# A change to a kernel

A Trainium2 kernel in raw Bass. Each change is traced through the code before it is run; then its result is given, and at the end why.

## The inputs

From the reference program:

~~~python
kernel_name = 'mk_macaron_d2_jaxref_r4_a1a2ec'
~~~

The reference program's inputs, by name, type and shape:

~~~text
L0_attn_x: float32 [8, 512, 256]
L0_attn_Wv: float32 [256, 256]
L0_attn_Wk: float32 [256, 256]
L0_attn_bk: float32 [256]
L0_attn_Wq: float32 [256, 256]
L0_attn_bq: float32 [256]
L0_attn_Wo: float32 [256, 256]
L0_ffn_w_gate: float32 [704, 256]
L0_ffn_w_up: float32 [704, 256]
L0_ffn_w_down: float32 [256, 704]
L1_attn_wq: float32 [256, 256]
L1_attn_aq: float32 [16, 256]
L1_attn_bq: float32 [256, 16]
L1_attn_wk: float32 [256, 256]
L1_attn_ak: float32 [16, 256]
L1_attn_bk: float32 [256, 16]
L1_attn_wv: float32 [256, 256]
L1_attn_av: float32 [16, 256]
L1_attn_bv: float32 [256, 16]
L1_attn_wo: float32 [256, 256]
L1_attn_ao: float32 [16, 256]
L1_attn_bo: float32 [256, 16]
L1_ffn_gamma_x: float32 [256]
L1_ffn_gamma_slot: float32 [256]
L1_ffn_slot_embeds: float32 [8, 128, 256]
L1_ffn_w1: float32 [256, 1024]
L1_ffn_w2: float32 [1024, 256]
~~~

## The kernel

This version passes the check below. Parts that the changes do not touch are left out, as marked.

~~~python
from contextlib import ExitStack
import numpy as np
import concourse.bass as bass
from concourse import mybir
B, T, D, P = 8, 512, 256, 128
NT = T // P
F, FC = 704, 6
FH = F // 2
NS, HID = 1024, 1024
NH, HD = 16, 16
VN = 2 * HD + 1
GROUP = (4, 2, 1, 1)
# ... lines 13 to 24 stand in the diff
PACE = {"f0": 45.0, "a0": 46.0, "a1": 110.0, "f1": 110.0}
LAST = {"f0": 62.0, "a0": 45.0, "a1": 145.0, "f1": 150.0}
# ... lines 27 to 47 left out
def at_a0(b):
    return AT["a0", b]
# ... lines 50 to 73 left out
W_SPLIT = {k: i + 1 for i, k in enumerate(("q", "k", "v", "o", "w1", "w2"))}
# ... lines 75 to 77 left out
def shape_constants():
# ... lines 79 to 88 stand in the diff
    for h in range(2):
# ... lines 90 to 100 left out
    def wait_ge(self, name, value):
        if value <= 0:
            return
        if self.notes is not None:
            self.notes.append(("wait", name, value))
        elif self.seen.get(name, 0) < value:
            self.eng.wait_ge(self.sems[name], value)
            self.seen[name] = value
    def tick(self):
        self.own += 1
        return self.own
# ... lines 112 to 119 left out
    def after(self, i, name, value):
        if self.q.notes is not None:
            self.q.notes.append(("after", i, name, value))
        self.free[i] = (name, value)
# ... lines 124 to 129 left out
    def then_inc(self, sem, by=1):
        self.notes[-1][3:5] = [self.names[id(sem)], by]
# ... lines 132 to 144 left out
    def activation(self, out, src, func, scale=1.0, bias=0.0, accum_out=None):
        plain = func in (mybir.ActivationFunctionType.Copy, mybir.ActivationFunctionType.Relu)
        return self.note((150 if accum_out is None else 330) + self.each(out, 0.853), None if plain else func)
    def tensor_copy(self, out, src):
        return self.vec(out, 0.75)
    def tensor_tensor(self, out, l, r, op):
        return self.note(630) if op == mybir.AluOpType.pow else self.vec(out)
    def tensor_scalar(self, out, *args):
        return self.note(150 + self.each(out, 3.75)) if self.kind == "pool" else self.vec(out, 0.55)
    def scalar_tensor_tensor(self, out, *args):
        return self.vec(out)
# ... lines 156 to 165 left out
    def dma_start(self, out, src, **kw):
        return self.note(60)
# ... lines 168 to 279 left out
def chain(stage, n):
    for i in range(n):
        yield from stage(i)
def bc(ap, n):
    return ap.unsqueeze(len(ap.shape)).broadcast_to(list(ap.shape) + [n])
# ... lines 285 to 291 stand in the diff
        def sb(name, shape, dt, st=ctx):
# ... lines 293 to 306 stand in the diff
                "a1_s2", "a1_ex", "a1_ph", "a1_pl", "a1_av", "a1_ri", "a1_c0", "a1_ca", "a1_c", "a1_cT", "a1_ch",
# ... lines 308 to 313 left out
        cst = sb("cst", [P, C_ALL], f32)
# ... lines 315 to 320 stand in the diff
        w1a = {n: [sb(f"a1w{n}{m}", [P, 2, D], f16) for m in "hl"] for n in "qkvo"}
        se = [sb(f"f1se{n}", [P, 2, NS], f16) for n in "hl"]
        w1 = [sb(f"f1w1{n}", [P, 2, HID], f16) for n in "hl"]
        w2 = [sb(f"f1w2{n}", [P, 8, D], f16) for n in "hl"]
        ln = {}
# ... lines 326 to 335 left out
        stA, stB, stC, stD = ExitStack(), ExitStack(), ExitStack(), ExitStack()
        a1 = {"xh": sb("a1xh", [P, 2, D], f32, stC), "xT": sb("a1xT", [P, 2, 2, T], f16, stC), "st": sb("a1st", [P, 2, 2, T], f16, stC),
              "Q": sb("a1Q", [P, 8, T], f16, stC), "K": sb("a1K", [P, 8, T], f16, stC), "V": sb("a1V", [P, 2, NT, NH, VN], f16, stC),
              "PT": sb("a1PT", [P, 2, 2, T], f32, stC), "pr": sb("a1pr", [P, 2, 2, 2, T], f16, stC),
              "nm": sb("a1nm", [P, 2, 8, NT], f32, stC),
              "mh": sb("a1mh", [P, 8, NT], f16, stC), "mt": sb("a1mt", [P, 2, 2, 4 * NT], f32, stC), "mr": sb("a1mr", [64, 2, P], f16, stC),
              "ri": sb("a1ri", [P, 2, 8], f32, stC), "c": sb("a1c", [P, 2, P], f32, stC), "cT": sb("a1cT", [P, 2, 2, T], f16, stC)}
# ... lines 343 to 345 left out
        f0 = {"xh": sb("f0xh", [P, 2, D], f32, stA), "Yx": sb("f0Yx", [P, 2 * D], f32, stA), "Mx": sb("f0Mx", [P, 2 * D], f32, stA),
              "scx": sb("f0scx", [P, 2, 2 * D // 16], f32, stA), "xT": sb("f0xT", [P, 2, 2, 2, 2 * P], f16, stA),
              "h": sb("f0h", [P, 3, F], f32, stA), "Y": sb("f0Y", [P, 2, FC * P], f32, stA), "M": sb("f0M", [P, 2, F], f32, stA),
              "sc": sb("f0sc", [P, 2, 2, F // 16], f32, stA), "hT": sb("f0hT", [P, 2, 2, FC * P], f16, stA),
              "gap": sb("f0gap", [P, 704], f32, stA)}
        w0 = {n: [sb(f"a0w{n}{m}", [P, 2, D], f16, stB) for m in "hl"] for n in "qkvo"}
# ... lines 352 to 358 stand in the diff
        wide = sb("wraw", [P, 4096], f32, stB)
# ... lines 360 to 367 left out
        xn = sb("f1xn", [P, NT, D], f32, stD)
# ... lines 369 to 379 left out
        wY = f0["h"][:, :, :].rearrange("p i n -> p (i n)")
        wM = f0["Y"][:, :, :].rearrange("p i n -> p (i n)")
# ... lines 382 to 385 left out
        gslot = wst[:, 256:512]
# ... lines 387 to 389 left out
        psum = ctx.enter_context(nc.psum_tensor("psum", [P, 8, 512], f32))
# ... lines 391 to 417 left out
        def sync(e, q, banks):
# ... lines 419 to 427 left out
            def weights():
# ... lines 429 to 441 left out
                for i, nm in enumerate(("L0_attn_bq", "L0_attn_bk")):
                    e.dma_start(bias0[:, i, :], a[nm].rearrange("(k p) -> p k", p=P),
# ... lines 444 to 453 stand in the diff
                e.dma_start(raw_se.rearrange("p (j d) -> p j d", d=D),
                            a["L1_ffn_slot_embeds"].rearrange("e t d -> (e t) d").rearrange("(j p) d -> p j d", p=P)).then_inc(s["w_dma2"], 16)
# ... lines 456 to 487 left out
        def tensor(e, q, banks):
# ... lines 489 to 491 left out
            def three(out, lh, ll, rh, rl, start, stop):
                e.matmul(out, lh, rh, start=start, stop=False)
                e.matmul(out, lh, rl, start=False, stop=False)
                return e.matmul(out, ll, rh, start=False, stop=stop)
# ... lines 496 to 636 left out
            def a0_blocks(b):
                S = at_a0(b)
                xT, kf, kT, qT = a0["xT"], a0["kf"], a0["kT"], a0["qT"]
                for n in range(NT):
# ... lines 641 to 650 left out
                    if n < NT - 1:
# ... lines 652 to 654 left out
                            ins = tr(v[:, D + c * P:D + (c + 1) * P], kf[:, c, ns])
# ... lines 656 to 662 stand in the diff
                    v = bank(5)[:, 0:P]
                    for c in range(2):
                        ins = three(v, kT[:, 0, c, ns], kT[:, 1, c, ns], qT[:, 0, c, ns], qT[:, 1, c, ns], c == 0, c == 1)
                    ins.then_inc(s["a0_a"])
                    banks.after(5, "a0_af", i + 1)
# ... lines 668 to 681 stand in the diff
                    ins.then_inc(s["a0_y"])
                    banks.after(6, "a0_yl", i + 1)
                    if n < NT - 1:
                        yield N + 6.2
                        q.wait_ge("a0_nl", 3 * b + n + 1)
                        kn = a0["kn"][:, n % 2, :, :]
# ... lines 688 to 694 stand in the diff
                S = at_a0(b)
# ... lines 696 to 746 left out
            def a1_first(b):
                S = at_a1(b)
                for c in range(2):
                    for g, (t, j0, n) in enumerate(A1_GROUPS):
# ... lines 751 to 754 left out
                        W = (t + 1) * P
# ... lines 756 to 775 left out
            def a1_second(b):
                S = at_a1(b)
                for c in range(2):
                    for g, (t, j0, n) in enumerate(A1_GROUPS):
                        yield S + a1_s2_at(c, g)
                        q.wait_ge(f"a1_m{c}", 64 * (b + 1))
                        W = (t + 1) * P
# ... lines 783 to 795 left out
            def a1_values(b):
                S = at_a1(b)
                for c in range(2):
                    for g, (t, j0, n) in enumerate(A1_GROUPS):
# ... lines 800 to 805 left out
                        W = (t + 1) * P
                        slot = ((2 * b + c) * NG + g) % 2
                        for i in range(n):
                            for odd in range(2):
                                h = 2 * (j0 + i) + odd
                                for kb in range(t + 1):
                                    for m in range(2):
                                        ins = e.matmul(cv[:, h, :], a1["pr"][:, slot, m, odd, i * W + kb * P:i * W + (kb + 1) * P],
# ... lines 814 to 820 stand in the diff
# ... lines 821 to 837 left out
            def f1_front(j):
# ... lines 839 to 845 stand in the diff
                        ins = tr(v[:, t * P:(t + 1) * P], xn[:, t, k * P:(k + 1) * P])
# ... lines 847 to 979 left out
            return [weights(),
                  *[chain(z, 2 * B) for z in (f0_tokens, f0_gate, f0_down)],
# ... lines 982 to 995 stand in the diff
                    q.wait_ge("w_T", g + 1)
# ... lines 997 to 999 left out
                    else:
                        src, dst = halves(key, psum[:, g % 8, :])
                        e.activation(dst[0], src, ACT.Copy, scale=1.0 if key[0] == "se" else WS).then_inc(s["w_h"])
# ... lines 1003 to 1019 stand in the diff
                        q.wait_ge("f0_u", 4 * (f - 1) + 2 * tp + 2)
                    e.activation(f0["xT"][:, tp, 0, :, :], psum[:, 0, :].rearrange("p (k n) -> p k n", k=2), ACT.Copy, scale=XS).then_inc(s["f0_xh"])
            def f0_hidden(f):
                S = at_f0(f)
                for t in range(NT):
# ... lines 1025 to 1028 left out
                    q.wait_ge("f0_g", ft + 1)
                    if ft >= 3:
# ... lines 1031 to 1040 stand in the diff
                    ft = 4 * f + t
                    G = S + 10.0 + 10.0 * t
                    for p in range(2):
# ... lines 1044 to 1049 left out
                        e.activation(f0["hT"][:, t % 2, 0, cs], src, ACT.Copy, scale=HS)
# ... lines 1051 to 1056 stand in the diff
                    e.activation(a0["xT"][:, 0, k, :], psum[:, 4 + k, :], ACT.Copy).then_inc(s["a0_xh"])
# ... lines 1058 to 1064 stand in the diff
            def a0_qk(b):
                S = at_a0(b)
                for g in range(4):
# ... lines 1068 to 1075 stand in the diff
                        e.activation(a0["kT"][:, 0, c, :], a0["kf"][:, c, :], ACT.Copy, scale=QS).then_inc(s["a0_kh"])
            def a0_blocks(b):
                S = at_a0(b)
                for n in range(NT):
# ... lines 1080 to 1082 left out
                    yield N + 1.0
# ... lines 1084 to 1104 stand in the diff
                                 scale=YS / (AS * VS)).then_inc(s["a0_yh"])
                    if n < NT - 1:
                        yield N + 7.9
                        q.wait_ge("a0_S", 3 * b + n + 1)
                        e.activation(a0["Sr"][:, m, 0, :, :], a0["S"][:, :, :], ACT.Copy, scale=SS / (QS * VS)).then_inc(s["a0_Sh"])
# ... lines 1110 to 1115 stand in the diff
                                 ACT.Copy).then_inc(s["a1_xh"])
# ... lines 1117 to 1164 left out
            def f1_front(j):
                S = at_f1(j)
                for k in range(2):
                    yield S + 7.3 + 1.0 * k
# ... lines 1169 to 1175 stand in the diff
                    t, hf = divmod(n, 2)
# ... lines 1177 to 1252 left out
        def vector(e, q, banks):
            def weights():
# ... lines 1255 to 1257 left out
                e.tensor_copy(idb[:, :], cst[:, C_ID:C_ID + P]).then_inc(s["w_k"])
                for i, (key, w) in enumerate((("gate", 1280), ("up", 1280), ("tail", 512), ("down", 1408))):
# ... lines 1260 to 1266 left out
                    e.tensor_scalar(sc_, sc_, 1.0 / 6.0, 1e-12, ALU.mult, ALU.max).then_inc(s["dve"])
# ... lines 1268 to 1281 stand in the diff
                        yield 6.0
                    q.wait_ge("w_q", i + 1)
            def weight_halves():
                for g, key in enumerate(W_GROUPS):
# ... lines 1286 to 1295 left out
                    if key == ("down", 3):
                        q.wait_ge("w_l", W_L[key])
                        e.memset(wd[0][0:64, FC - 1, :], 0.0).then_inc(s["w_k"])
                        e.memset(wd[1][0:64, FC - 1, :], 0.0).then_inc(s["w_k"])
# ... lines 1300 to 1311 stand in the diff
                    e.bn_stats(wst[:, 8 * j:8 * j + 6], raw_se[:, j * D:(j + 1) * D]).then_inc(s["dve"])
# ... lines 1313 to 1321 left out
                e.tensor_tensor(mn[:, :], mn[:, :], m8[:, :, 1], ALU.add).then_inc(s["w_sq"])
# ... lines 1323 to 1332 left out
                    e.scalar_tensor_tensor(sj, sj, mn[:, j:j + 1], gslot, ALU.mult, ALU.mult).then_inc(s["w_se"])
            def normalize(c, b, up_to):
# ... lines 1335 to 1340 left out
                for t in range(NT):
# ... lines 1342 to 1351 stand in the diff
                yield S
                if f < B:
# ... lines 1354 to 1372 stand in the diff
                    e.tensor_scalar(c_, c_, 1.0 / 6.0, 1e-12, ALU.mult, ALU.max).then_inc(s["dve"])
# ... lines 1374 to 1387 stand in the diff
                    e.scalar_tensor_tensor(xT[:, 1, :, :], psum[:, 0, :].rearrange("p (k n) -> p k n", k=2), XS, xT[:, 0, :, :],
                                           ALU.mult, ALU.subtract).then_inc(s["f0_xl"])
            def f0_hidden(f):
                S = at_f0(f)
                for t in range(NT):
# ... lines 1393 to 1401 left out
                    e.scalar_tensor_tensor(h3, psum[:, 2:4, 0:FH], 1.0 / (XS * WS), h3, ALU.mult, ALU.mult).then_inc(s["f0_th"])
# ... lines 1403 to 1409 left out
                    e.tensor_scalar(c_, c_, 1.0 / 6.0, 1e-12, ALU.mult, ALU.max).then_inc(s["dve"])
# ... lines 1411 to 1428 stand in the diff
                    ft = 4 * f + t
# ... lines 1430 to 1432 left out
                    e.scalar_tensor_tensor(x, psum[:, 2, 0:D], 0.5 / (HS * WS), x, ALU.mult, ALU.add).then_inc(s["f0_xu"])
            def a0_front(b):
# ... lines 1435 to 1460 stand in the diff
                    e.scalar_tensor_tensor(a0["kT"][:, 1, c, :], a0["kf"][:, c, :], QS, a0["kT"][:, 0, c, :],
                                           ALU.mult, ALU.subtract).then_inc(s["a0_kl"])
            def a0_blocks(b):
                S = at_a0(b)
                for n in range(NT):
# ... lines 1466 to 1481 stand in the diff
                    e.scalar_tensor_tensor(yT[:, 1, :, qrows(n)], psum[:, 6, 0:D].rearrange("p (c t) -> p c t", c=2), YS / (AS * VS),
# ... lines 1483 to 1496 left out
            def a0_update(b):
                S = at_a0(b)
                for t in range(NT):
# ... lines 1500 to 1506 stand in the diff
                e.memset(a1["K"][32:64, :, :], MAXROW).then_inc(s["a1_on"])
# ... lines 1508 to 1511 left out
            def a1_front(b):
# ... lines 1513 to 1526 stand in the diff
                    e.tensor_tensor(a1["xT"][:, 1, :, ts], psum[:, 2, :].rearrange("p (k n) -> p k n", k=2), a1["xT"][:, 0, :, ts],
# ... lines 1528 to 1532 left out
                    e.scalar_tensor_tensor(a1["st"][:, i % 2, 1, :], psum[:, 2, :], (0.25, 1.0)[k] / WS,
                                           a1["st"][:, i % 2, 0, :], ALU.mult, ALU.subtract).then_inc(s["a1_sl"])
# ... lines 1535 to 1572 left out
            def a1_ctx(b):
                S = at_a1(b)
                cT = a1["cT"]
                for c in range(2):
                    for t in range(NT):
                        n = 8 * b + 4 * c + t
# ... lines 1579 to 1592 stand in the diff
                        if c == 1:
# ... lines 1594 to 1597 left out
            def f1_front(j):
# ... lines 1599 to 1626 left out
                if j == 0:
# ... lines 1628 to 1638 stand in the diff
                    e.tensor_tensor(f1xT[:, 1, k, :], psum[:, 4 + k, :], f1xT[:, 0, k, :], ALU.subtract).then_inc(s["f1_xl"])
# ... lines 1640 to 1739 left out
        def gpsimd(e, q, banks):
            def powers(c, up_to, done, n, rms=False):
                st, mv, ve, rstd = ln[c]
                q.wait_ge("w_pw", 2)
                q.wait_ge(up_to, n)
# ... lines 1745 to 1751 stand in the diff
            def a0_powers(b):
# ... lines 1753 to 1763 left out
                e.tensor_tensor(wst[:, 120:128], mn[:, :], wst[:, 112:120], ALU.pow).then_inc(s["w_pw"])
# ... lines 1765 to 1770 left out
                    e.tensor_tensor(blocks16(v), blocks16(f0["Yx"][:, :]), bc(f0["scx"][:, 0, :], 16), ALU.mult).then_inc(s["f0_xq"])
# ... lines 1772 to 1780 left out
            def f0_halves(f):
                S = at_f0(f)
                for t in range(NT):
                    ft = 4 * f + t
                    G = S + 10.0 + 10.0 * t
                    for p in range(2):
                        cs = slice(4 * P * p, 4 * P * p + (4 * P, 2 * P)[p])
                        yield G + 16.5 + 1.2 * p
# ... lines 1789 to 1805 stand in the diff
# ... lines 1806 to 1815 left out
            def f1_mlp(j):
                S = at_f1(j)
                for c in range(4):
                    for hp in range(4):
                        yield S + 50.0 + 20.0 * c + 1.6 * hp + 3.2
                        q.wait_ge("f1_hh", 16 * j + 4 * c + hp + 1)
# ... lines 1822 to 1828 stand in the diff
# ... lines 1829 to 1857 left out
~~~

## The check

Each version is built for the chip and then run in the instruction-level simulator with its race detector on. The run must end, and the outputs must be finite and agree with the reference within bounds. A version can fail by a data race, a semaphore race, a deadlock, NaN or inf, wrong values, a read of memory that it has not written, or a refusal by the build. The simulator fills memory that was never written with NaN and refuses most reads of bytes that still belong to an earlier tile.

## Change 1, to the kernel above

~~~diff
--- before.py
+++ after.py
@@ -13,12 +13,12 @@
 DECAY = 0.99
 MAXROW = 4096.0
 WS, XS, HS = 64.0, 64.0, 16.0
-QS, AS, VS, SS, YS = 1024.0, 64.0, 256.0, 16.0, 16.0
+QS, AS, VS, SS, YS = 1024.0, 16.0, 256.0, 4.0, 4.0
 SLS, VA = 16.0, 16.0
 BETA = DECAY ** P
-C_ID, C_ROW, C_MASK, C_VB, C_MAG, C_BF = 0, 128, 256, 384, 385, 386
+C_ID, C_MASK, C_KB, C_OUT, C_BF = 0, 128, 256, 257, 258
 C_ALL = C_BF + 288
-MAGIC = 1.5 * 2.0 ** 22
+MAGIC = 2.0 ** 23 / 1.9
 TIE = 1.0 - 2.0 ** -22
 FULL = slice(0, T)
 T0 = 55.0
@@ -79,10 +79,9 @@
     i = np.arange(P, dtype=np.float64)
     c = np.zeros((P, C_ALL), np.float64)
     c[:, C_ID:C_ID + P] = np.eye(P)
-    c[:, C_ROW:C_ROW + P] = QS * DECAY ** i[None, :]
     c[:, C_MASK:C_MASK + P] = np.where(i[:, None] <= i[None, :], AS / (QS * QS) * DECAY ** (-i[:, None]), 0.0)
-    c[:, C_VB] = DECAY * DECAY ** (P - 1 - i)
-    c[:, C_MAG] = -MAGIC
+    c[:, C_KB] = QS * DECAY * DECAY ** (P - 1 - i)
+    c[:, C_OUT] = DECAY ** i / (YS * WS)
     c = c.astype(np.float32)
     neg = np.where(i[None, :] <= i[:, None], 0.0, -1e30).astype(np.float32)
     m = np.zeros((P, 2, 2, P), np.float32)
@@ -285,7 +284,7 @@
 def blocks16(ap):
     return ap.rearrange("p (n k) -> p n k", k=16)
 def build(nc, a):
-    f32, bf16, f16, u32 = mybir.dt.float32, mybir.dt.bfloat16, mybir.dt.float16, mybir.dt.uint32
+    f32, bf16, f16 = mybir.dt.float32, mybir.dt.bfloat16, mybir.dt.float16
     ALU, ACT, AX = mybir.AluOpType, mybir.ActivationFunctionType, mybir.AxisListType.X
     ctx = ExitStack()
     with ctx:
@@ -293,14 +292,14 @@
             return st.enter_context(nc.sbuf_tensor(name, shape, dt))
         s = {}
         for name in (
-                "dve", "w_dma", "w_dma2", "w_dma3", "w_qm", "w_qr", "w_q", "w_sq", "w_pw", "w_se", "w_T", "w_h", "w_l", "w_b",
-                "w_sh", "w_sl", "w_k",
+                "dve", "w_dma", "w_dma2", "w_dma3", "w_qy", "w_qr", "w_q", "w_sq", "w_pw", "w_se", "w_T", "w_h", "w_l", "w_b",
+                "w_sh", "w_sl", "w_k", "w_g",
                 "xin0", "xin1", "xin2", "xin3", "out",
                 "ln_ve", "ln_rs", "a0_ve", "a0_rs",
-                "f0_xm", "f0_xr", "f0_xy", "f0_xq", "f0_xT", "f0_xh", "f0_xl", "f0_g", "f0_u", "f0_si", "f0_th",
+                "f0_xn", "f0_xm", "f0_xr", "f0_xy", "f0_xq", "f0_xT", "f0_xh", "f0_xl", "f0_g", "f0_u", "f0_si", "f0_th",
                 "f0_hm", "f0_hr", "f0_hy", "f0_hq", "f0_hT", "f0_hY", "f0_hl", "f0_dn", "f0_xu",
-                "a0_xn", "a0_xT", "a0_xh", "a0_xl", "a0_pj", "a0_sg", "a0_qr", "a0_qh", "a0_ql", "a0_kh", "a0_kl",
-                "a0_v", "a0_kt", "a0_a", "a0_vf", "a0_vb", "a0_vh", "a0_vl", "a0_nh", "a0_nl", "a0_af", "a0_ah",
+                "a0_xn", "a0_xT", "a0_xh", "a0_xl", "a0_pj", "a0_sg", "a0_qh", "a0_ql", "a0_kh", "a0_kl",
+                "a0_v", "a0_kt", "a0_a", "a0_vh", "a0_vl", "a0_nh", "a0_nl", "a0_af",
                 "a0_al", "a0_y", "a0_yh", "a0_yl", "a0_kv", "a0_S", "a0_Sh", "a0_Sl", "a0_o", "a0_xu",
                 "a1_xn", "a1_xT", "a1_xh", "a1_xl", "a1_pj", "a1_sh", "a1_sl", "a1_q0", "a1_q1", "a1_k0", "a1_k1",
                 "a1_on", "a1_v", "a1_vh", "a1_vl", "a1_s1", "a1_m", "a1_mt", "a1_mT", "a1_mr", "a1_m0", "a1_m1",
@@ -315,6 +314,7 @@
         idb = sb("idb", [P, P], bf16)
         pw = sb("pw", [P, 8], f32)
         gx = sb("gx", [P, D], f32)
+        g1 = sb("g1", [P, 2], f32)
         xb = sb("x", [P, B, NT, D], f32)
         ident = cst[:, C_ID:C_ID + P]
         neg = cst[:, C_BF:C_ALL].bitcast(bf16)
@@ -352,7 +352,7 @@
         bias0 = sb("a0b", [P, 2, 2], f32, stB)
         a0 = {"xh": sb("a0xh", [P, NT, D], f32, stB), "xT": sb("a0xT", [P, 2, 2, T], f16, stB), "qT": sb("a0qT", [P, 2, 2, T], f16, stB),
               "kf": sb("a0kf", [P, 2, T], f32, stB), "kT": sb("a0kT", [P, 2, 2, T], f16, stB), "qf": sb("a0qf", [P, 2, T], f32, stB),
-              "kn": sb("a0kn", [P, 2, 2, D], f16, stB), "vf": sb("a0vf", [P, 2, 2, D], f32, stB), "v": sb("a0v", [P, 2, 2, 2, D], f16, stB),
+              "kn": sb("a0kn", [P, 2, 2, D], f16, stB), "vf": sb("a0vf", [P, 2, 2, D], f32, stB), "v": sb("a0v", [P, 2, 2, D], f16, stB),
               "af": sb("a0af", [P, 2, P], f32, stB), "a": sb("a0a", [P, 2, 2, P], f16, stB), "S": sb("a0S", [P, 2, D], f32, stB),
               "Sr": sb("a0Sr", [P, 2, 2, 2, D], f16, stB)}
         yT = a0["xh"][:, :, :].rearrange("p t d -> p (t d)").bitcast(f16).rearrange("p (m c t) -> p m c t", m=2, c=2)
@@ -444,10 +444,12 @@
                                 allow_slow_non_contiguous=True).then_inc(s["w_dma2"], 16)
                 e.dma_start(gslot, a["L1_ffn_gamma_slot"].partition_broadcast(P)).then_inc(s["w_dma2"], 16)
                 e.dma_start(gx[:, :], a["L1_ffn_gamma_x"].partition_broadcast(P)).then_inc(s["w_dma2"], 16)
+                e.dma_start(g1[:, :], a["L1_ffn_gamma_x"].rearrange("(k p) -> p k", p=P),
+                            allow_slow_non_contiguous=True).then_inc(s["w_dma2"], 16)
                 e.dma_start(raw_w1.rearrange("p (k n) -> p k n", k=2),
                             a["L1_ffn_w1"].rearrange("(k p) n -> p k n", p=P)).then_inc(s["w_dma2"], 16)
                 yield 45.0
-                q.wait_ge("w_dma2", 144)
+                q.wait_ge("w_dma2", 160)
                 q.wait_ge("w_T", W_N["down", 3])
                 e.dma_start(raw_w2.rearrange("p (j d) -> p j d", d=D),
                             a["L1_ffn_w2"].rearrange("(j p) d -> p j d", p=P)).then_inc(s["w_dma2"], 16)
@@ -656,7 +658,7 @@
                         ins.then_inc(s["a0_kt"])
                         banks.after(4, "a0_nl", 3 * b + n + 1)
                     else:
-                        banks.after(4, "a0_vf", i + 1)
+                        banks.after(4, "a0_vl", i + 1)
                     yield N + 2.5
                     q.wait_ge("a0_ql", 2 * b + 2)
                     q.wait_ge("a0_kl", 2 * b + 2)
@@ -668,14 +670,14 @@
                     yield N + 5.2
                     q.wait_ge("a0_vl", i + 1)
                     q.wait_ge("a0_al", i + 1)
-                    vv, am = a0["v"][:, n % 2, :, :, :], a0["a"][:, n % 2, :, :]
+                    vv, am = a0["v"][:, n % 2, :, :], a0["a"][:, n % 2, :, :]
                     if n > 0:
                         q.wait_ge("a0_Sl", 3 * b + n)
                         Sr = a0["Sr"][:, (n - 1) % 2, :, :, :]
                     v = bank(6)
                     for c in range(2):
                         cs = slice(c * P, (c + 1) * P)
-                        ins = three(v[:, cs], vv[:, 0, 0, cs], vv[:, 1, 0, cs], am[:, 0, :], am[:, 1, :], True, n == 0)
+                        ins = three(v[:, cs], vv[:, 0, cs], vv[:, 1, cs], am[:, 0, :], am[:, 1, :], True, n == 0)
                         if n > 0:
                             for d in range(2):
                                 ins = three(v[:, cs], Sr[:, 0, d, cs], Sr[:, 1, d, cs], qT[:, 0, d, ns], qT[:, 1, d, ns], False, d == 1)
@@ -688,7 +690,7 @@
                         v = bank(7)
                         for c in range(2):
                             cs = slice(c * P, (c + 1) * P)
-                            ins = three(v[:, c * D:(c + 1) * D], kn[:, 0, cs], kn[:, 1, cs], vv[:, 0, 1, :], vv[:, 1, 1, :], True, True)
+                            ins = three(v[:, c * D:(c + 1) * D], kn[:, 0, cs], kn[:, 1, cs], vv[:, 0, :], vv[:, 1, :], True, True)
                         ins.then_inc(s["a0_kv"])
                         banks.after(7, "a0_S", 3 * b + n + 1)
             def a0_out(b):
@@ -814,7 +816,7 @@
                                                        a1["V"][:, b % 2, kb, 8 * c + h, :], start=kb == 0 and m == 0, stop=kb == t and m == 1)
                         ins.then_inc(s["a1_av"])
                         if g == a1_last_group(t):
-                            banks.after(3, "a1_ca", 8 * b + 4 * c + t + 1)
+                            banks.after(3, "a1_c", 8 * b + 4 * c + t + 1)
             def a1_out(b):
                 S = at_a1(b)
                 cT = a1["cT"]
@@ -839,7 +841,7 @@
                 S = at_f1(j)
                 for k in range(2):
                     yield S + 6.5 + 0.8 * k
-                    q.wait_ge("f1_u", j + 1)
+                    q.wait_ge("f1_u", 4 * j + 4)
                     bk = 4 + k
                     v = bank(bk)
                     for t in range(NT):
@@ -982,14 +984,17 @@
                   *[chain(z, B) for z in (a0_front, a0_blocks, a0_out, a1_front, a1_first, a1_maxima, a1_second, a1_values, a1_out)],
                   *[chain(z, 2 * B) for z in (f1_front, f1_slots, f1_slots2, f1_second, f1_mlp, f1_combine)]]
         def scalar(e, q, banks):
+            def scaled(c, b, out, t):
+                st, mv, ve, rstd = ln[c]
+                return e.activation(out, xb[:, b, t, :], ACT.Identity, bias=rstd[:, 1, t:t + 1], scale=rstd[:, 0, t:t + 1])
             def weights():
                 yield 0.0
                 q.wait_ge("w_dma", 96)
                 for i, (key, n) in enumerate((("gate", 1280), ("up", 1280), ("tail", 512), ("down", 1408))):
                     yield (5.0, 12.0, 19.0, 28.0)[i]
-                    m2 = wM[0:64 if key == "tail" else P, 0:n]
-                    q.wait_ge("w_qm", i + 1)
-                    e.activation(m2, m2, ACT.Relu, scale=MAGIC, bias=cst[0:m2.shape[0], C_MAG:C_MAG + 1]).then_inc(s["w_qr"])
+                    rows = slice(0, 64 if key == "tail" else P)
+                    q.wait_ge("w_qy", i + 1)
+                    e.activation(wM[rows, 0:n], wY[rows, 0:n], ACT.Abs, scale=MAGIC).then_inc(s["w_qr"])
             def weight_halves():
                 for g, key in enumerate(W_GROUPS):
                     yield w_at(key) + 1.0
@@ -1003,17 +1008,26 @@
             def straight():
                 for i, key in enumerate(W_SPLIT):
                     yield 44.0 + 2.0 * i
-                    q.wait_ge("w_dma2", 176 if key == "w2" else 144)
+                    q.wait_ge("w_dma2", 192 if key == "w2" else 160)
                     src, dst = raw_split(key)
-                    e.activation(dst[0], src, ACT.Copy, scale=WS).then_inc(s["w_sh"])
+                    if key == "w1":
+                        q.wait_ge("w_g", 1)
+                        for k in range(2):
+                            e.activation(dst[0][:, k, :], src[:, k, :], ACT.Copy, scale=g1[:, k:k + 1]).then_inc(s["w_sh"])
+                    else:
+                        e.activation(dst[0], src, ACT.Copy, scale=WS).then_inc(s["w_sh"])
             def f0_tokens(f):
                 S = at_f0(f)
                 for tp in range(2):
                     n = 2 * f + tp
+                    yield S + 2.0 + 20.0 * tp
+                    q.wait_ge("ln_rs", 2 * (f + 1))
+                    q.wait_ge("f0_xT", n)
+                    for i in range(2):
+                        scaled("x", f % B, f0["xh"][:, i, :], 2 * tp + i).then_inc(s["f0_xn"])
                     yield S + 4.0 + 20.0 * tp
-                    q.wait_ge("w_dma", 96)
                     q.wait_ge("f0_xm", n + 1)
-                    e.activation(f0["Mx"][:, :], f0["Mx"][:, :], ACT.Relu, scale=MAGIC, bias=cst[:, C_MAG:C_MAG + 1]).then_inc(s["f0_xr"])
+                    e.activation(f0["Mx"][:, :], f0["Yx"][:, :], ACT.Abs, scale=MAGIC).then_inc(s["f0_xr"])
                     yield S + 7.8 + 20.0 * tp
                     q.wait_ge("f0_xT", n + 1)
                     if f > 0:
@@ -1031,10 +1045,9 @@
                         q.wait_ge("f0_hT", 2 * (ft - 2))
                     e.activation(f0["h"][:, ft % 3, :].rearrange("p (i n) -> p i n", i=2), psum[:, 0:2, 0:FH], ACT.Silu,
                                  scale=1.0 / (XS * WS)).then_inc(s["f0_si"])
-                    yield G + 8.0
+                    yield G + 7.2
                     q.wait_ge("f0_hm", ft + 1)
-                    m2 = f0["M"][:, t % 2, :]
-                    e.activation(m2, m2, ACT.Relu, scale=MAGIC, bias=cst[:, C_MAG:C_MAG + 1]).then_inc(s["f0_hr"])
+                    e.activation(f0["M"][:, t % 2, :], f0["Y"][:, t % 2, 0:F], ACT.Abs, scale=MAGIC).then_inc(s["f0_hr"])
             def f0_halves(f):
                 S = at_f0(f)
                 for t in range(NT):
@@ -1051,6 +1064,11 @@
                         e.activation(f0["Y"][:, t % 2, cs], src, ACT.Copy, scale=HS).then_inc(s["f0_hY"])
             def a0_front(b):
                 S = at_a0(b)
+                yield S + 2.0
+                q.wait_ge("a0_rs", 2 * (b + 1))
+                q.wait_ge("a0_xu", 4 * b)
+                for t in range(NT):
+                    scaled("a", b, a0["xh"][:, t, :], t).then_inc(s["a0_xn"])
                 for k in range(2):
                     yield S + 4.3 + 1.0 * k
                     q.wait_ge("a0_xT", 2 * b + k + 1)
@@ -1058,7 +1076,7 @@
                 for g in range(4):
                     i, c = divmod(g, 2)
                     yield S + 8.0 + 1.5 * g
-                    q.wait_ge("w_dma2", 144)
+                    q.wait_ge("w_dma2", 160)
                     q.wait_ge("a0_pj", 4 * b + g + 1)
                     f = a0["qf"][:, c, :] if i == 0 else a0["kf"][:, c, :]
                     e.activation(f, psum[:, (6, 7, 4, 5)[g], :], ACT.Sigmoid, bias=bias0[:, i, c:c + 1], scale=1.0 / WS).then_inc(s["a0_sg"])
@@ -1068,8 +1086,8 @@
                     i, c = divmod(g, 2)
                     if i == 0:
                         yield S + 9.4 + 1.5 * g
-                        q.wait_ge("a0_qr", 2 * b + c + 1)
-                        e.activation(a0["qT"][:, 0, c, :], a0["qf"][:, c, :], ACT.Copy).then_inc(s["a0_qh"])
+                        q.wait_ge("a0_sg", 4 * b + c + 1)
+                        e.activation(a0["qT"][:, 0, c, :], a0["qf"][:, c, :], ACT.Copy, scale=QS).then_inc(s["a0_qh"])
                     else:
                         yield S + 8.8 + 1.5 * g
                         q.wait_ge("a0_sg", 4 * b + g + 1)
@@ -1084,21 +1102,14 @@
                     q.wait_ge("a0_v", i + 1)
                     if n < NT - 1:
                         q.wait_ge("a0_kt", 3 * b + n + 1)
-                    q.wait_ge("a0_vl", i - 1)
-                    e.activation(a0["vf"][:, m, 0, :], psum[:, 4, 0:D], ACT.Copy, scale=float(1.0 - DECAY) * VS / WS).then_inc(s["a0_vf"])
+                    q.wait_ge("a0_y", i - 1)
+                    if n > 1:
+                        q.wait_ge("a0_kv", 3 * b + n - 1)
+                    e.activation(a0["v"][:, m, 0, :], psum[:, 4, 0:D], ACT.Copy, scale=float(1.0 - DECAY) * VS / WS).then_inc(s["a0_vh"])
                     if n < NT - 1:
                         yield N + 1.6
                         q.wait_ge("a0_kv", 3 * b + n - 1 if n > 1 else 3 * b)
-                        e.activation(a0["kn"][:, m, 0, :], psum[:, 4, D:2 * D], ACT.Copy, scale=QS).then_inc(s["a0_nh"])
-                    yield N + 2.8
-                    q.wait_ge("a0_vb", i + 1)
-                    q.wait_ge("a0_y", i - 1)
-                    if n > 1:
-                        q.wait_ge("a0_kv", 3 * b + n - 1)
-                    e.activation(a0["v"][:, m, 0, :, :], a0["vf"][:, m, :, :], ACT.Copy).then_inc(s["a0_vh"])
-                    yield N + 3.9
-                    q.wait_ge("a0_af", i + 1)
-                    e.activation(a0["a"][:, m, 0, :], a0["af"][:, m, :], ACT.Copy).then_inc(s["a0_ah"])
+                        e.activation(a0["kn"][:, m, 0, :], psum[:, 4, D:2 * D], ACT.Copy, scale=cst[:, C_KB:C_KB + 1]).then_inc(s["a0_nh"])
                     yield N + 6.2
                     q.wait_ge("a0_y", i + 1)
                     e.activation(yT[:, 0, :, qrows(n)], psum[:, 6, 0:D].rearrange("p (c t) -> p c t", c=2), ACT.Copy,
@@ -1110,6 +1121,12 @@
             def a1_front(b):
                 S = at_a1(b)
                 for tp in range(2):
+                    yield S + 2.2 + 3.0 * tp
+                    q.wait_ge("f0_xu", 2 * B * NT)
+                    q.wait_ge("ln_rs", 2 * (2 * B + b + 1))
+                    q.wait_ge("a1_xT", 2 * b + tp)
+                    for i in range(2):
+                        scaled("x", b, a1["xh"][:, i, :], 2 * tp + i).then_inc(s["a1_xn"])
                     yield S + 4.2 + 3.0 * tp
                     q.wait_ge("a1_xT", 2 * b + tp + 1)
                     e.activation(a1["xT"][:, 0, :, 2 * tp * P:(2 * tp + 2) * P], psum[:, 2, :].rearrange("p (k n) -> p k n", k=2),
@@ -1169,7 +1186,7 @@
                     q.wait_ge("f1_xT", 2 * j + k + 1)
                     e.activation(f1xT[:, 0, k, :], psum[:, 4 + k, :], ACT.Copy).then_inc(s["f1_xh"])
                 yield S + 9.5
-                q.wait_ge("f1_u", j + 1)
+                q.wait_ge("f1_u", 4 * j + 4)
                 q.wait_ge("f1_sl", 8 * j)
                 e.activation(xn_h[:, :, 0:D], xn[:, :, :], ACT.Copy).then_inc(s["f1_nh"])
                 for n in range(8):
@@ -1268,14 +1285,12 @@
                     q.wait_ge("dve", q.tick())
                     e.reciprocal(rc_, sc_).then_inc(s["dve"])
                     q.wait_ge("dve", q.tick())
-                    e.scalar_tensor_tensor(blocks16(y2), blocks16(src), -TIE, bc(rc_, 16), ALU.mult, ALU.mult).then_inc(s["dve"])
-                    q.wait_ge("dve", q.tick())
-                    e.tensor_scalar(m2.bitcast(u32), y2.bitcast(u32), 0x7F800000, None, ALU.bitwise_and).then_inc(s["w_qm"])
+                    e.scalar_tensor_tensor(blocks16(y2), blocks16(src), -TIE, bc(rc_, 16), ALU.mult, ALU.mult).then_inc(s["w_qy"])
                     yield (5.5, 12.5, 19.5, 28.5)[i]
                     q.wait_ge("w_qr", i + 1)
-                    e.scalar_tensor_tensor(y2, m2, MAGIC, y2, ALU.add, ALU.add).then_inc(s["dve"])
+                    e.scalar_tensor_tensor(y2, m2, MAGIC, y2, ALU.max, ALU.add).then_inc(s["dve"])
                     q.wait_ge("dve", q.tick())
-                    e.scalar_tensor_tensor(y2, m2, MAGIC, y2, ALU.add, ALU.subtract).then_inc(s["dve"])
+                    e.scalar_tensor_tensor(y2, m2, MAGIC, y2, ALU.max, ALU.subtract).then_inc(s["dve"])
                     q.wait_ge("dve", q.tick())
                     e.tensor_tensor(blocks16(src), blocks16(y2), bc(sc_, 16), ALU.mult).then_inc(s["w_q"])
                     if key == "gate":
@@ -1300,12 +1315,23 @@
             def straight():
                 for i, key in enumerate(W_SPLIT):
                     yield 45.0 + 2.0 * i
-                    q.wait_ge("w_sh", i + 1)
                     src, dst = raw_split(key)
-                    e.scalar_tensor_tensor(dst[1], src, WS, dst[0], ALU.mult, ALU.subtract).then_inc(s["w_sl"])
+                    if key == "w1":
+                        q.wait_ge("w_sh", i + 2)
+                        for k in range(2):
+                            ins = e.scalar_tensor_tensor(dst[1][:, k, :], src[:, k, :], g1[:, k:k + 1], dst[0][:, k, :], ALU.mult, ALU.subtract)
+                    else:
+                        q.wait_ge("w_sh", i + 1 + (i > W_SPLIT["w1"] - 1))
+                        ins = e.scalar_tensor_tensor(dst[1], src, WS, dst[0], ALU.mult, ALU.subtract)
+                    ins.then_inc(s["w_sl"])
             def slot_weights():
+                yield 33.0
+                q.wait_ge("w_dma2", 160)
+                e.tensor_scalar(g1[:, :], g1[:, :], WS, None, ALU.mult).then_inc(s["w_g"])
+                e.tensor_tensor(gslot, gslot, gx[:, :], ALU.mult).then_inc(s["dve"])
+                q.tick()
                 yield 40.0
-                q.wait_ge("w_dma2", 176)
+                q.wait_ge("w_dma2", 192)
                 e.memset(wst[:, 112:120], 0.5).then_inc(s["dve"])
                 q.tick()
                 for j in range(8):
@@ -1342,10 +1368,10 @@
                     e.bn_aggr(mv[:, t, :], st[:, t, :]).then_inc(s["dve"])
                     k = q.tick()
                 q.wait_ge("dve", k)
+                if c != "p":
+                    e.tensor_scalar(ve[:, 1, :], mv[:, :, 0], -1.0, None, ALU.mult).then_inc(s["dve"])
+                    q.wait_ge("dve", q.tick())
                 e.tensor_scalar(ve[:, 0, :], mv[:, :, 1], 1e-5, None, ALU.add).then_inc(s[up_to])
-            def scaled(c, b, out, t, row):
-                st, mv, ve, rstd = ln[c]
-                return e.tensor_scalar(out, xb[:, b, t, :], mv[:, t, 0:1], rstd[:, row, t:t + 1], ALU.subtract, ALU.mult)
             def f0_tokens(f):
                 S = at_f0(f)
                 b = f % B
@@ -1354,19 +1380,15 @@
                     q.wait_ge(f"xin{b % 4}", 16 * (b // 4 + 1))
                 else:
                     q.wait_ge("a0_xu", 4 * b + 4)
+                q.wait_ge("f0_xn", 4 * f)
                 normalize("x", b, "ln_ve")
                 xh, Yx, Mx = f0["xh"], f0["Yx"][:, :], f0["Mx"][:, :]
                 v = xh[:, :, :].rearrange("p t d -> p (t d)")
                 c_, r_ = f0["scx"][:, 0, :], f0["scx"][:, 1, :]
                 for tp in range(2):
                     n = 2 * f + tp
-                    yield S + 2.0 + 20.0 * tp
-                    q.wait_ge("ln_rs", f + 1)
-                    q.wait_ge("f0_xT", n)
-                    for i in range(2):
-                        scaled("x", b, xh[:, i, :], 2 * tp + i, 0).then_inc(s["dve"])
-                        k = q.tick()
-                    q.wait_ge("dve", k)
+                    yield S + 2.8 + 20.0 * tp
+                    q.wait_ge("f0_xn", 2 * n + 2)
                     q.wait_ge("f0_xq", n)
                     e.tensor_reduce(c_, blocks16(v), AX, ALU.max, apply_absolute_value=True).then_inc(s["dve"])
                     q.wait_ge("dve", q.tick())
@@ -1374,14 +1396,12 @@
                     q.wait_ge("dve", q.tick())
                     e.reciprocal(r_, c_).then_inc(s["dve"])
                     q.wait_ge("dve", q.tick())
-                    e.scalar_tensor_tensor(blocks16(Yx), blocks16(v), -TIE, bc(r_, 16), ALU.mult, ALU.mult).then_inc(s["dve"])
-                    q.wait_ge("dve", q.tick())
-                    e.tensor_scalar(Mx.bitcast(u32), Yx.bitcast(u32), 0x7F800000, None, ALU.bitwise_and).then_inc(s["f0_xm"])
+                    e.scalar_tensor_tensor(blocks16(Yx), blocks16(v), -TIE, bc(r_, 16), ALU.mult, ALU.mult).then_inc(s["f0_xm"])
                     yield S + 4.6 + 20.0 * tp
                     q.wait_ge("f0_xr", n + 1)
-                    e.scalar_tensor_tensor(Yx, Mx, MAGIC, Yx, ALU.add, ALU.add).then_inc(s["dve"])
+                    e.scalar_tensor_tensor(Yx, Mx, MAGIC, Yx, ALU.max, ALU.add).then_inc(s["dve"])
                     q.wait_ge("dve", q.tick())
-                    e.scalar_tensor_tensor(Yx, Mx, MAGIC, Yx, ALU.add, ALU.subtract).then_inc(s["f0_xy"])
+                    e.scalar_tensor_tensor(Yx, Mx, MAGIC, Yx, ALU.max, ALU.subtract).then_inc(s["f0_xy"])
                     yield S + 8.4 + 20.0 * tp
                     q.wait_ge("f0_xh", n + 1)
                     xT = f0["xT"][:, tp, :, :, :]
@@ -1411,18 +1431,14 @@
                     q.wait_ge("dve", q.tick())
                     e.reciprocal(r_, c_).then_inc(s["dve"])
                     q.wait_ge("dve", q.tick())
-                    e.scalar_tensor_tensor(blocks16(Y), blocks16(h), -TIE, bc(r_, 16), ALU.mult, ALU.mult).then_inc(s["dve"])
+                    e.scalar_tensor_tensor(blocks16(Y), blocks16(h), -TIE, bc(r_, 16), ALU.mult, ALU.mult).then_inc(s["f0_hm"])
+                    yield G + 8.5
+                    q.wait_ge("f0_hr", ft + 1)
+                    e.scalar_tensor_tensor(Y, M, MAGIC, Y, ALU.max, ALU.add).then_inc(s["dve"])
                     k = q.tick()
-                    yield G + 7.2
+                    yield G + 9.4
                     q.wait_ge("dve", k)
-                    e.tensor_scalar(M.bitcast(u32), Y.bitcast(u32), 0x7F800000, None, ALU.bitwise_and).then_inc(s["f0_hm"])
-                    yield G + 9.2
-                    q.wait_ge("f0_hr", ft + 1)
-                    e.scalar_tensor_tensor(Y, M, MAGIC, Y, ALU.add, ALU.add).then_inc(s["dve"])
-                    k = q.tick()
-                    yield G + 10.2
-                    q.wait_ge("dve", k)
-                    e.scalar_tensor_tensor(Y, M, MAGIC, Y, ALU.add, ALU.subtract).then_inc(s["f0_hy"])
+                    e.scalar_tensor_tensor(Y, M, MAGIC, Y, ALU.max, ALU.subtract).then_inc(s["f0_hy"])
             def f0_update(f):
                 S = at_f0(f)
                 for t in range(NT):
@@ -1435,26 +1451,17 @@
                 S = at_a0(b)
                 yield S
                 q.wait_ge("f0_xu", 4 * b + 4)
-                q.wait_ge("a0_xu", 4 * b)
+                q.wait_ge("a0_xn", 4 * b)
                 normalize("a", b, "a0_ve")
-                yield S + 2.0
-                q.wait_ge("a0_rs", b + 1)
-                for t in range(NT):
-                    scaled("a", b, a0["xh"][:, t, :], t, 0).then_inc(s["a0_xn"])
                 for k in range(2):
                     yield S + 5.0 + 1.0 * k
                     q.wait_ge("a0_xh", 2 * b + k + 1)
                     e.tensor_tensor(a0["xT"][:, 1, k, :], psum[:, 4 + k, :], a0["xT"][:, 0, k, :], ALU.subtract).then_inc(s["a0_xl"])
-                row = cst[:, C_ROW:C_ROW + P].unsqueeze(1).broadcast_to([P, NT, P])
                 for c in range(2):
-                    yield S + 8.7 + 1.5 * c
-                    q.wait_ge("a0_sg", 4 * b + c + 1)
-                    f = a0["qf"][:, c, :]
-                    q4 = f.rearrange("p (n t) -> p n t", t=P)
-                    e.tensor_tensor(q4, q4, row, ALU.mult).then_inc(s["a0_qr"])
                     yield S + 10.3 + 1.5 * c
                     q.wait_ge("a0_qh", 2 * b + c + 1)
-                    e.tensor_tensor(a0["qT"][:, 1, c, :], f, a0["qT"][:, 0, c, :], ALU.subtract).then_inc(s["a0_ql"])
+                    e.scalar_tensor_tensor(a0["qT"][:, 1, c, :], a0["qf"][:, c, :], QS, a0["qT"][:, 0, c, :],
+                                           ALU.mult, ALU.subtract).then_inc(s["a0_ql"])
                 for c in range(2):
                     yield S + 12.7 + 1.5 * c
                     q.wait_ge("a0_kh", 2 * b + c + 1)
@@ -1466,16 +1473,23 @@
                     N = S + 12.0 + 7.0 * n
                     i = 4 * b + n
                     m = n % 2
+                    yield N + 2.0
+                    q.wait_ge("a0_vh", i + 1)
+                    e.scalar_tensor_tensor(a0["v"][:, m, 1, :], psum[:, 4, 0:D], float(1.0 - DECAY) * VS / WS, a0["v"][:, m, 0, :],
+                                           ALU.mult, ALU.subtract).then_inc(s["a0_vl"])
                     if n < NT - 1:
                         yield N + 2.4
                         q.wait_ge("a0_nh", 3 * b + n + 1)
-                        e.scalar_tensor_tensor(a0["kn"][:, m, 1, :], psum[:, 4, D:2 * D], QS, a0["kn"][:, m, 0, :],
+                        q.wait_ge("a0_vl", i + 1)
+                        e.scalar_tensor_tensor(a0["kn"][:, m, 1, :], psum[:, 4, D:2 * D], cst[:, C_KB:C_KB + 1], a0["kn"][:, m, 0, :],
                                                ALU.mult, ALU.subtract).then_inc(s["a0_nl"])
                     yield N + 3.3
                     q.wait_ge("a0_a", i + 1)
+                    q.wait_ge("a0_y", i - 1)
                     e.tensor_tensor(a0["af"][:, m, :], psum[:, 5, 0:P], cst[:, C_MASK:C_MASK + P], ALU.mult).then_inc(s["a0_af"])
-                    yield N + 4.5
-                    q.wait_ge("a0_ah", i + 1)
+                    q.wait_ge("a0_af", i + 1)
+                    e.tensor_copy(a0["a"][:, m, 0, :], a0["af"][:, m, :]).then_inc(s["dve"])
+                    q.wait_ge("dve", q.tick())
                     e.tensor_tensor(a0["a"][:, m, 1, :], a0["af"][:, m, :], a0["a"][:, m, 0, :], ALU.subtract).then_inc(s["a0_al"])
                     yield N + 6.9
                     q.wait_ge("a0_yh", i + 1)
@@ -1500,7 +1514,7 @@
                     yield S + 42.0 + 0.7 * t
                     q.wait_ge("a0_o", 4 * b + t + 1)
                     x = xb[:, b, t, :]
-                    e.scalar_tensor_tensor(x, psum[:, 4 + t, 0:D], 1.0 / (YS * WS), x, ALU.mult, ALU.add).then_inc(s["a0_xu"])
+                    e.scalar_tensor_tensor(x, psum[:, 4 + t, 0:D], cst[:, C_OUT:C_OUT + 1], x, ALU.mult, ALU.add).then_inc(s["a0_xu"])
             def a1_constants():
                 yield at_a1(0) - 5.0
                 q.wait_ge("f0_xu", 2 * B * NT)
@@ -1513,14 +1527,10 @@
                 S = at_a1(b)
                 yield S
                 q.wait_ge("f1_xu", 4 * (b + 1))
-                q.wait_ge("f0_xu", 2 * B * NT)
+                q.wait_ge("f0_xn", 8 * B)
+                q.wait_ge("a1_xn", 4 * b)
                 normalize("x", b, "ln_ve")
                 for tp in range(2):
-                    yield S + 2.2 + 3.0 * tp
-                    q.wait_ge("ln_rs", 2 * B + b + 1)
-                    q.wait_ge("a1_xT", 2 * b + tp)
-                    for i in range(2):
-                        scaled("x", b, a1["xh"][:, i, :], 2 * tp + i, 0).then_inc(s["a1_xn"])
                     yield S + 5.0 + 3.0 * tp
                     q.wait_ge("a1_xh", 2 * b + tp + 1)
                     ts = slice(2 * tp * P, (2 * tp + 2) * P)
@@ -1579,14 +1589,15 @@
                         A = S + a1_done_at(c, t)
                         cv = psum[:, 3, 0:8 * VN].rearrange("p (h n) -> p h n", h=8)
                         ri, c3 = a1["ri"][:, t % 2, :], a1["c"][:, t % 2, :].rearrange("p (h d) -> p h d", d=HD)
+                        cs = psum[:, 3, 8 * VN:8 * VN + P].rearrange("p (h d) -> p h d", d=HD)
                         yield A + 0.8
                         q.wait_ge("a1_av", (2 * b + c) * NG + a1_last_group(t) + 1)
                         e.reciprocal(ri, cv[:, :, HD]).then_inc(s["a1_ri"])
                         yield A + 1.7
                         q.wait_ge("a1_c0", n + 1)
-                        e.tensor_tensor(c3, cv[:, :, 0:HD], c3, ALU.add).then_inc(s["a1_ca"])
+                        e.tensor_tensor(cs, cv[:, :, 0:HD], c3, ALU.add).then_inc(s["a1_ca"])
                         q.wait_ge("a1_ca", n + 1)
-                        e.tensor_tensor(c3, c3, bc(ri, HD), ALU.mult).then_inc(s["a1_c"])
+                        e.tensor_tensor(c3, cs, bc(ri, HD), ALU.mult).then_inc(s["a1_c"])
                         yield A + 4.2
                         q.wait_ge("a1_ch", n + 1)
                         e.tensor_tensor(cT[:, 1, c, qrows(t)], psum[:, 2, 0:P], cT[:, 0, c, qrows(t)], ALU.subtract).then_inc(s["a1_cl"])
@@ -1628,11 +1639,7 @@
                     e.memset(xn_h[:, :, D:D + 1], 1.0).then_inc(s["dve"])
                     q.wait_ge("dve", q.tick())
                 for t in range(NT):
-                    scaled("p", b, xn[:, t, :], t, 2).then_inc(s["dve"])
-                    k = q.tick()
-                q.wait_ge("dve", k)
-                q.wait_ge("w_dma2", 176)
-                e.tensor_tensor(xn[:, :, :], xn[:, :, :], gx[:, :].unsqueeze(1).broadcast_to([P, NT, D]), ALU.mult).then_inc(s["f1_u"])
+                    e.tensor_scalar(xn[:, t, :], xb[:, b, t, :], mv[:, t, 0:1], rstd[:, 2, t:t + 1], ALU.subtract, ALU.mult).then_inc(s["f1_u"])
                 for k in range(2):
                     yield S + 8.0 + 1.0 * k
                     q.wait_ge("f1_xh", 2 * j + k + 1)
@@ -1745,7 +1752,11 @@
                 ins = e.tensor_tensor(rstd[:, 0, :], ve[:, 0, :], pw[:, 0:4], ALU.pow)
                 if rms:
                     ins = e.tensor_tensor(rstd[:, 1, :], mv[:, :, 1], pw[:, 4:8], ALU.pow)
-                ins.then_inc(s[done])
+                    ins.then_inc(s[done])
+                else:
+                    ins.then_inc(s[done])
+                    q.wait_ge(done, 2 * n - 1)
+                    e.tensor_tensor(rstd[:, 1, :], ve[:, 1, :], rstd[:, 0, :], ALU.mult).then_inc(s[done])
             def f0_powers(f):
                 yield at_f0(f) + 1.5
                 powers("x", "ln_ve", "ln_rs", f + 1)
@@ -1789,17 +1800,6 @@
                         q.wait_ge("f0_hY", 2 * ft + p + 1)
                         e.tensor_tensor(f0["hT"][:, t % 2, 1, cs], f0["Y"][:, t % 2, cs], f0["hT"][:, t % 2, 0, cs],
                                         ALU.subtract).then_inc(s["f0_hl"])
-            def a0_values(b):
-                S = at_a0(b)
-                for n in range(NT):
-                    N = S + 12.0 + 7.0 * n
-                    i, m = 4 * b + n, n % 2
-                    yield N + 2.0
-                    q.wait_ge("a0_vf", i + 1)
-                    e.tensor_scalar(a0["vf"][:, m, 1, :], a0["vf"][:, m, 0, :], cst[:, C_VB:C_VB + 1], None, ALU.mult).then_inc(s["a0_vb"])
-                    yield N + 3.6
-                    q.wait_ge("a0_vh", i + 1)
-                    e.tensor_tensor(a0["v"][:, m, 1, :, :], a0["vf"][:, m, :, :], a0["v"][:, m, 0, :, :], ALU.subtract).then_inc(s["a0_vl"])
             def a1_probs(b):
                 S = at_a1(b)
                 for c in range(2):
@@ -1822,7 +1822,7 @@
                         e.tensor_tensor(hT1[:, 1, 2 * hp:2 * hp + 2, :], gg[:, hp % 2, :, :], hT1[:, 0, 2 * hp:2 * hp + 2, :],
                                         ALU.subtract).then_inc(s["f1_hl"])
             return [weights(), *[chain(z, 2 * B) for z in (f0_powers, f0_products, f0_hidden, f0_halves)],
-                  *[chain(z, B) for z in (a0_powers, a0_values, a1_powers, a1_probs)],
+                  *[chain(z, B) for z in (a0_powers, a1_powers, a1_probs)],
                   *[chain(z, 2 * B) for z in (f1_powers, f1_mlp)]]
         order, _ = rehearse({"sp": sync, "pool": gpsimd, "act": scalar, "dve": vector, "pe": tensor}, s)
         block = ctx.enter_context(nc.Block())
~~~

### Trace

1. Hunks in order:
- Constants: AS 16, SS 4, YS 4, MAGIC 2^23/1.9. Columns C_ROW, C_VB, C_MAG become C_KB=256, C_OUT=257; C_BF=258.
- Semaphores: w_qy, w_g, f0_xn added; w_qm, a0_qr, a0_vf, a0_vb, a0_ah dropped. `g1` [P,2] added; `a0["v"]` becomes [P,2,2,D].
- Sync: one more DMA, totals 144→160 and 176→192.
- Tensor: bank 4 release on a0_vl, bank 3 release on a1_c, new `vv` indices, f1_u 4j+4.
- Scalar: LayerNorm apply as Identity, Abs for the magic, scaled w1, q and v halves straight from source.
- Vector: max-form rounding, `g1` and `gslot` folding, ve row 1, a0 v low half and a high half, C_OUT in the update, `cs` in bank 3, four f1_u per j.
- Pool: rstd row 1, `a0_values` removed.

2. Rounding. MAGIC = 4415057 lies in [2^22, 2^23), ulp 0.5. For |y|<1 the max gives MAGIC, so the step is 0.5. For |y| in [1,1.9) it stays 0.5; [1.9,3.8) gives 1; [3.8,6] gives 2. Values 1.9 to 2 round to 2 and 3.8 to 4 round to 4, as the old exponent form did. The exceptions are slivers at most about 1e-6 wide where the sum crosses 2^23 or 2^24. The last operation gives m-(m+y), the negated rounded y, and the source has the minus sign. Holds.

3. Mx is now written by ScalarE from Yx. ScalarE waits `f0_xm` n+1, incremented by the Yx write, which vector issues behind its earlier reads of Mx; it also waits `f0_xq` n first. Vector rewrites Yx only after `f0_xr` n+1. M/Y with f0_hm/f0_hr and wM/wY with w_qy/w_qr have the same form. Closed.

4. LayerNorm counts. Pool increments twice per call: n=1 waits 1 and ends at 2; n=17 (a1, b=0) waits 33 and ends at 34. ScalarE waits 2(f+1) or 2(2B+b+1), so 34 matches. f0_xn rises by 4 per f; vector waits 2n+2, and 8B=64 is 16 passes of 4. a1_xn 4b and a0_xn 4b keep rstd and ve from being overwritten early. ve row 1 is written and waited before `ve[:, 0, :]` increments up_to. The shape of ve is in left-out lines. `a0["xh"]` also holds yT; `q.wait_ge("a0_xu", 4 * b)` on ScalarE closes that overlap.

5. Weights. The added g1 DMA gives 10·16=160 and 12·16=192. w_sh: q..o reach 4, w1 adds two for 6, vector waits i+2=6; w2 reaches 7, vector waits 5+1+1=7. w_sl still rises once per key. ScalarE reads g1 after w_g. gamma_x moves into the slot rows and the w1 rows, both linear in xn. Closed on the printed lines.

6. Scales in a0. Mask AS/QS² times QS² times VS gives 16·256=4096; SS·QS=4·1024=4096. They agree. The query factor DECAY^i leaves q and comes back as C_OUT per token partition; the key factor sits in C_KB, also a token partition of the transposed k. The largest a is 16·3.6·256, about 14700, inside fp16. Closed.

7. `a1_ctx`: `cs` takes columns 264 to 391 of bank 3, inside 512. Each instruction has one PSUM input. PE reuse of bank 3 now waits a1_c at 8b+4c+t+1, the last read. Closed. f1_u at 4j+4 matches four increments.

8. a0 buffers. `a` slot m: vector waits a0_y i-1, the reader of block i-2. `v` slot m: ScalarE waits a0_y i-1 and, for n>1, a0_kv 3b+n-1; at n=2 that is block 0. At n=0 of a later batch, `a0_xu` 4b lies after every kv of the previous batch. Vector's `v` low half follows a0_vh. Closed.

9. Bank 4 in a0_blocks. Who reads it, and in what order? ScalarE issues two reads: columns 0:D, `.then_inc(s["a0_vh"])`, then columns D:2D into kn, `.then_inc(s["a0_nh"])`, the second waiting only on a0_kv. Vector's first read is new: `q.wait_ge("a0_vh", i + 1)` then `scalar_tensor_tensor(a0["v"][:, m, 1, :], psum[:, 4, 0:D], ...)`. Take b=0, n=0: a0_vh reaches 1, a0_kv needs 0, so ScalarE's kn read and vector's v read of bank 4 are both free to start. At n=1 the kn read waits a0_kv 0; at n=2 it waits 1, normally long met. At n=3 there is no kn read and no overlap.

10. Is there another order between those two? The vector wait on `a0_nh` stands only before the later kn low half, which also waits a0_vl. Nothing makes the v low half wait for a0_nh, nor ScalarE's kn read wait for a0_vl. The yields N+1.6 and N+2.0 are planned times, not waits. In the kernel before the change, ScalarE alone read the v columns, and vector's one read came after a0_nh, so bank 4 never had two readers.

11. Does a read against a read count? The Trainium skill's PSUM page says a ScalarE read and a VectorE read in one bank and quadrant raise PSUM_COLLISION even at disjoint columns, and asks for guarding by bank. Both instructions cover all 128 partitions, so all four quadrants meet. Whether the simulator's detector counts two reads is not shown by the printed lines; that is the doubt.

12. The release of bank 4 to PE is sound: a0_nl follows both a0_nh and a0_vl, and n=3 uses a0_vl. No PE write joins the conflict.

13. Weighing: arithmetic, counts and buffer reuse close. The one fault is the unordered pair on bank 4 for n=0,1,2 of every batch, met first in batch 0. The forecast is a PSUM bank conflict, with a substantial chance of passing if only writes are checked.

Verdict before the run: it fails with a data race (chance of passing: 45 in 100).

### Result

The version failed with a data race.

~~~text
PsumBankConflict: PSUM bank conflict (core 0): DVE READ(psum) and the earlier Activation READ(psum) both use PSUM bank 4, partitions 0-31, and nothing orders them: the earlier instruction is Activation instruction #104 and engine DVE is only synchronized with Activation instructions through #103.
Prior Instruction I-2120 : ACT Activation out=[dt.float16@a0kn_set:[[1024, 128], [1, 256]]] in=[dt.float32@psum_set+2304:[[4096, 128], [1, 256]], 0, dt.float32@cst_set+256:[[546, 128], [1, 1]], 0] func=ActivationFunctionType.Copy  update:S[s_a0_nh]++1
Current Instruction I-7888 : DVE TensorScalarPtr wait:S[s_a0_vh]>=1 out=[dt.float16@a0v_set+256:[[1024, 128], [1, 256]]] in=[dt.float32@psum_set+2048:[[4096, 128], [1, 256]], 0.040000000000000036, dt.float16@a0v_set:[[1024, 128], [1, 256]]] op0=AluOpType.mult reverse0=False op1=AluOpType.subtract reverse1=False apply_transpose=False is_tensor_scalar_addr=False is_scalar_tensor_tensor=True is_tensor_tensor_scan=False negate_second_output=False  update:S[s_a0_vl]++1
~~~

## Trying a fix

Steps 9 to 11 found this: I-2120 is the ScalarE kn read (`psum_set+2304`, `a0_nh`), Activation instruction #104; I-7888 is VectorE's v low half (`psum_set+2048`, `a0_vl`), ordered only through #103 by `a0_vh`. The repair tried here supplies a wait for `a0_nh`.

~~~diff
--- before.py
+++ after.py
@@ -1476,4 +1476,6 @@
                     yield N + 2.0
                     q.wait_ge("a0_vh", i + 1)
+                    if n < NT - 1:
+                        q.wait_ge("a0_nh", 3 * b + n + 1)
                     e.scalar_tensor_tensor(a0["v"][:, m, 1, :], psum[:, 4, 0:D], float(1.0 - DECAY) * VS / WS, a0["v"][:, m, 0, :],
                                            ALU.mult, ALU.subtract).then_inc(s["a0_vl"])
~~~

For n of 0 to 2, VectorE now reads bank 4 only after both ScalarE reads; block 3 has no kn read. The count 3b+n+1 is the one the kn low half already used. ScalarE's kn read itself waits for `a0_kv` from block n-2 or the previous batch, and the v high half before it on ScalarE for `a0_v`, `a0_kt` and `a0_y`; none of these needs this block's v low half, so no cycle is visible. What remains is a fault that the early stop hid, such as in the attention context or folded gamma, part of it in left-out lines. Chance of passing: 80 in 100.

The patched version passed the check.

The run confirms that the added wait clears the bank 4 conflict and that no second fault within the check's reach was hidden. The patched version was not run on a chip. The patch cures the fault: for `n < NT - 1` vector waits for both ScalarE reads. It gives up only the overlap of ScalarE's kn read with the v low half. The later wait for `a0_nh` stays and now adds nothing.

## Why change 1 failed

The rule that decides the case goes by bank and quadrant, for two reads and for disjoint columns too; the check applies it, and so does the Trainium skill's PSUM page. By that page a chip is harmed as well: reads that overlap in time raise `PSUM_COLLISION` and mostly return wrong data.

Before the change the v low half came from SBUF `vf` on Pool, and vector's one read here, of the kn columns, waited for `a0_nh`.

The trace in hindsight. Steps 9 and 10 decided it. One clause of step 10 is false: "bank 4 never had two readers". In `a0_blocks` of the kernel before the change both ScalarE and vector read bank 4, with vector's kn read ordered behind `a0_nh`. Step 11's open doubt is settled: the detector does count two reads at disjoint columns. Step 4 left the shape of `ve` to left-out lines; the patched version keeps that code, so the check accepts it.

To carry over. When a change moves a PSUM read to another engine, check it against every access to that bank by other engines that shares a 32-partition quadrant with it, reads and disjoint columns included, and require that waits order it against each of them, before or after. An increment from an earlier read on a queue does not cover a later read on that queue.
